# A change to a kernel

A Trainium2 kernel in raw Bass. Each change is traced through the code before it is run; then its result is given, and at the end why.

## The inputs

From the reference program:

~~~python
kernel_name = 'mk_gnn_resnorm_d4_gnn_r16_0a25a1'
~~~

The reference program's inputs, by name, type and shape:

~~~text
x: float32 [3125, 256]
src: int32 [53125]
dst: int32 [53125]
edge_type_3: int32 [53125]
edge_type_8: int32 [53125]
edge_weight: float32 [53125]
node_type_4: int32 [3125]
L0_gnn_W: float32 [256, 256]
L0_gnn_M: float32 [256, 256]
L1_gnn_W0: float32 [256, 256]
L1_gnn_al0: float32 [4, 64]
L1_gnn_ar0: float32 [4, 64]
L1_gnn_b0: float32 [256]
L1_gnn_W1: float32 [256, 256]
L1_gnn_al1: float32 [4, 64]
L1_gnn_ar1: float32 [4, 64]
L1_gnn_b1: float32 [256]
L2_gnn_W_Q: float32 [3, 4, 8, 32, 32]
L2_gnn_W_K: float32 [3, 4, 8, 32, 32]
L2_gnn_W_V: float32 [3, 4, 8, 32, 32]
L2_gnn_W_E: float32 [3, 3, 8, 32, 32]
L2_gnn_mu: float32 [3, 8, 3]
L2_gnn_Wo: float32 [3, 256, 256]
L2_gnn_bo: float32 [3, 256]
L2_gnn_ln1_g: float32 [3, 256]
L2_gnn_ln1_b: float32 [3, 256]
L2_gnn_ln2_g: float32 [3, 256]
L2_gnn_ln2_b: float32 [3, 256]
L2_gnn_w1: float32 [3, 256, 1024]
L2_gnn_b1: float32 [3, 1024]
L2_gnn_w2: float32 [3, 1024, 256]
L2_gnn_b2: float32 [3, 256]
L2_gnn_out_g: float32 [256]
L2_gnn_out_b: float32 [256]
L3_gnn_weight: float32 [8, 8192]
~~~

## The kernel

This version passes the check below. Parts that the changes do not touch are left out, as marked.

~~~python
from collections import namedtuple
from contextlib import ExitStack, contextmanager
import numpy as np
import concourse.bass as bass
from concourse import mybir
F32 = mybir.dt.float32
BF16 = mybir.dt.bfloat16
I32 = mybir.dt.int32
ALU = mybir.AluOpType
ACT = mybir.ActivationFunctionType
AX = mybir.AxisListType
P = 128
N = 3125
D = 256
E = 53125
T = -(-N // P)
NP = T * P
TAIL = N - (T - 1) * P
HD = 8
EP, EJ = 128, 416
RG, RP = 4, 104
SORT_J = 16
# ... lines 23 to 25 left out
PAIRS = (E + 255 * T) // 256
PAIRS += -PAIRS % 8
CH = 2 * PAIRS
BODY = 8
CHS = (E + (P - 1) * T) // P
CHS += -CHS % BODY
NBODY = CHS // BODY
WC = P // HD
NW = CH // WC
NWS = -(-CHS // WC)
REC = 8
F_SRC, F_I3, F_I8, F_W, F_LO, F_DST = range(6)
LG = 4
# ... lines 39 to 42 left out
W8 = D + HD
# ... lines 44 to 49 left out
class Link:
    def __init__(self, eng, sem, idle=None):
        self.idle = idle
        self.eng, self.sem, self.base, self.n, self.i, self.per = eng, sem, 0, 0, None, 0
# ... lines 54 to 57 left out
    def wait(self, at=None):
# ... lines 59 to 66 left out
    def loop(self, count, per):
# ... lines 68 to 72 left out
        self.i, self.n = None, 0
        self.base += count * per
def build(nc, io):
    out = io["out"]
# ... lines 77 to 84 stand in the diff
    keep_ts = nc.dram_tensor("keep_ts", (1, CHS), I32, kind="Internal").ap()
    lo_row_s = nc.dram_tensor("lo_row_s", (1, CHS * P), BF16, kind="Internal").ap()
    keep_lp = nc.dram_tensor("keep_lp", (P, CH), F32, kind="Internal").ap()
    keep_tp = nc.dram_tensor("keep_tp", (1, PAIRS), I32, kind="Internal").ap()
    keep_pen = nc.dram_tensor("keep_pen", (P, NW * (P + 1)), BF16, kind="Internal").ap()
    keep_link = nc.dram_tensor("keep_link", (P, NW * 2 * LH), BF16, kind="Internal").ap()
# ... lines 91 to 93 left out
    def keep(name, shape, dt=F32):
        return outer.enter_context(nc.sbuf_tensor(name, shape, dt))
    iota_row = keep("iota_row", [P, P])
    ident = keep("ident", [P, P])
# ... lines 98 to 100 left out
    X = keep("X", [P, T + 1, D])
    idx3_i = keep("idx3_i", [P, CH], I32)
    map_i = keep("map_i", [P, LG], I32)
    H = keep("H", [P, T, D])
# ... lines 105 to 107 left out
    def stage():
        with nc.cleanup_on_exit():
            with ExitStack() as st:
                class S:
                    def sb(self, name, shape, dt=F32):
                        return st.enter_context(nc.sbuf_tensor(nc.make_name(name, True), shape, dt))
                    def ps(self, name, shape, dt=F32):
                        return st.enter_context(nc.psum_tensor(nc.make_name(name, True), shape, dt))
                    def sem(self, name):
                        return nc.alloc_semaphore(nc.make_name(name, True))
# ... lines 118 to 125 left out
    def bc(ap, axis, n):
        v = ap.unsqueeze(axis)
        shape = list(v.shape)
        shape[axis] = n
        return v.to_broadcast(shape)
# ... lines 131 to 152 left out
    with ExitStack() as sorting:
        def skeep(name, shape, dt=F32):
            return sorting.enter_context(nc.sbuf_tensor(name, shape, dt))
        R = skeep("R", [EP, EJ, REC])
        hi_c = skeep("hi_c", [EP, EJ])
        oh_hi = skeep("oh_hi", [EP, EJ, T], BF16)
        with stage() as s:
            rows_i = s.sb("rows_i", [RP, 4, RG * EP], I32)
            rows = s.sb("rows", [RP, 7, RG * EP])
# ... lines 162 to 236 left out
        with stage() as s:
            oh = s.sb("oh", [EP, 2, SORT_J, P], BF16)
            pc = [s.ps(f"pc{k}", [P, 512]) for k in range(2)]
            s_o, s_m, s_e = (s.sem(n) for n in ("o", "m", "e"))
# ... lines 241 to 269 left out
        with stage() as s:
# ... lines 271 to 280 left out
            below = s.sb("below", [P, 2 * LG, T])
# ... lines 282 to 296 left out
            oh = s.sb("oh", [EP, SORT_J, P], BF16)
# ... lines 298 to 306 left out
            W = s.sb("W", [P, 2, 2, D])
# ... lines 308 to 315 left out
            py = s.ps("py", [P, 512])
# ... lines 317 to 319 left out
            s_tri, s_o, s_t, s_a, s_l, s_v, s_f, s_r, s_go, s_out = (
# ... lines 321 to 325 left out
            with nc.Block() as blk:
# ... lines 327 to 409 left out
                def _(e):
                    def rows(t):
                        e.wait_ge(s_pw, t + 1)
                        nc.scalar.copy(H[:, t, :] if t < T else beyond_h[:, :], pw[:, 0:D]).then_inc(s_ew, 1)
                        e.wait_ge(s_py, t + 1)
                        if t >= 2:
                            e.wait_ge(s_yo[t % 2], 16 * (t // 2))
                        nc.scalar.copy(ys[:, t % 2, :], py[:, 0:D]).then_inc(s_ey, 1)
# ... lines 418 to 436 left out
                def _(e):
                    L = Link(e, s_v)
                    nc.vector.memset(ty_i[:, :], 0).then_inc(s_tz, 1)
                    B = Link(e, s_vp)
# ... lines 441 to 549 left out
    neg_i = keep("neg_i", [P, P])
    def tables(es, pair):
        nw, n, steps_ = (NW, CH, PAIRS) if pair else (NWS, CHS, CHS)
        own = lambda name, shape, dt=F32: es.enter_context(nc.sbuf_tensor(nc.make_name(name, True), shape, dt))
        return Lay(nw, pair, own("tile_", [1, steps_], I32), own("lo_", [P, n]), lo_row_p if pair else lo_row_s,
                   own("pen", [P, nw, P + 1], BF16), own("link", [P, nw, 2 * LH], BF16))
    def tiles_at(engine, table, i, n):
        _, vals = nc.values_load_multi_w_load_instructions(
            table[0:1, bass.ds(i, n)], engines=[engine], min_val=0, max_val=T - 1,
            skip_runtime_bounds_check_because="they come from a minimum with T - 1")
# ... lines 560 to 582 stand in the diff
            tail = scratch[:, scratch.shape[1] - 3 * P:]
            FR, S1 = tail[:, 0:2 * P], tail[:, 2 * P:3 * P]
            F, R = FR[:, 0:P], FR[:, P:2 * P]
            oht = s.sb("oht", [P, LOB, NHALF], BF16)
            scw = s.sb("scw", [P, 2, HD, WC])
            inF, inR, outF, outR = (s.sb(n, [P, 2, LH]) for n in ("inF", "inR", "outF", "outR"))
            colF, colR = (s.sb(n, [P, 32]) for n in ("colF", "colR"))
# ... lines 590 to 606 stand in the diff
            s_lo = [s.sem(f"lo{k}") for k in range(LOB)]
            with nc.Block() as blk:
                @blk.sync
                def _(e):
                    if plus is not None:
                        e.dma_start(bb[:, :], plus[1].unsqueeze(0).to_broadcast([P, D])).then_inc(s_bb, 16)
                    for k in range(2 * nw - (NQ - quads(nw - 1)) // 2):
                        if k >= LOB:
                            e.wait_ge(s_q, 2 * (k - LOB + 1))
                        e.dma_start(oht[:, k % LOB, :], lo_row[:, k * NHALF:(k + 1) * NHALF].to_broadcast([P, NHALF])
                                    ).then_inc(s_lo[k % LOB], 16)
                @blk.gpsimd
# ... lines 619 to 630 stand in the diff
                def _(e):
                    e.sem_inc(s_pp, 2 * NU)
                    def tiles(w):
                        return tiles_at(mybir.EngineType.PE, lay.tile, w * NU, QU * quads(w))
                    def qrows(w, tl, q):
                        e.wait_ge(s_ev, 2 * w + q // 2 + 1)
                        if dots:
                            e.wait_ge(s_mul, w * NQ + q + 1)
                        elif q == 0:
                            e.wait_ge(s_red, w + 1)
                        for c in range(4 * q, 4 * q + 4):
                            tile_ = tl[c // UC]
                            if dots:
                                o = pq[q % 2][:, (c % 4) * D:(c % 4 + 1) * D]
                            else:
                                o = pq[w % 2][:, c * HD:(c + 1) * HD]
                            lhs = oht[:, (2 * w + q // 2) % LOB, (c % 8) * P:(c % 8 + 1) * P]
                            for r in range(3):
                                last = nc.tensor.matmul(o, lhs, Qs[:, bass.ds(tile_, 1), r, :].rearrange("p a d -> p (a d)"),
# ... lines 650 to 668 stand in the diff
                        e.wait_ge(s_ex, w + 1)
                        e.wait_ge(s_oh, 2 * w + 1)
                        first_row = oh[0:1, w % 2, 0, :]
                        nc.tensor.matmul(fac, one_r[:, :], one_r[:, 0:HD], start=True, stop=False)
                        nc.tensor.matmul(fac, first_row, neg_r[:, :], start=False, stop=False)
                        nc.tensor.matmul(fac, first_row, gr[:, :], start=False, stop=True).then_inc(s_fac, 1)
                    def agg(w, n):
                        if n % HU == 0:
                            e.wait_ge(s_oh, 2 * w + n // HU + 1)
                        if n == 0:
                            e.wait_ge(s_ex, w + 1)
                        if dots and n == NU - 1:
                            e.wait_ge(s_mp, w + 1)
                        elif n % QU == 0:
# ... lines 683 to 710 stand in the diff
                        e.wait_ge(s_lo[k % LOB], 16 * (k // LOB + 1))
                        nc.scalar.activation(oht[:, k % LOB, :], oht[:, k % LOB, :], ACT.Abs, scale=-1.0, bias=part_c[:, :]
                                             ).then_inc(s_ac, 1)
                        e.wait_ge(s_ac, k + 1)
                        nc.scalar.activation(oht[:, k % LOB, :], oht[:, k % LOB, :], ACT.Relu, scale=-1.0, bias=1.0
                                             ).then_inc(s_ev, 1)
                    def rows(w, h):
                        e.wait_ge(s_pp, w * NU + HU * (h + 1))
                        for c in range(8 * h, 8 * h + 8):
                            last = nc.scalar.activation(oh[:, w % 2, c, :], iota_row[:, :], ACT.Abs, scale=-1.0,
                                                        bias=lo_s[:, w * WC + c:w * WC + c + 1])
                        last.then_inc(s_ab, 1)
                        e.wait_ge(s_ab, 2 * w + h + 1)
                        half = oh[:, w % 2, 8 * h:8 * h + 8, :]
                        nc.scalar.activation(half, half, ACT.Relu, scale=-1.0, bias=1.0).then_inc(s_oh, 1)
                    def own_share(w):
# ... lines 727 to 755 stand in the diff
                    e.sem_inc(s_mul, 2)
                    e.sem_inc(s_red, 2)
                    e.sem_inc(s_acc, NB)
                    C.do(nc.vector.memset(inF[:, :, :], -BIG))
                    C.do(nc.vector.memset(inR[:, :, :], -BIG))
                    C.wait()
                    c_base, c_per, m_per = C.n, 11, 2
                    flat = lambda a: a.rearrange("p h e -> p (h e)")
                    at_c = lambda a, o: a[:, :, o:o + 2 * WC - 1:2]
                    two = lambda a: a.rearrange("p (h c) -> p h c", h=2)
                    def dot(w, q):
# ... lines 767 to 773 stand in the diff
                        nc.vector.tensor_reduce(scw[:, w % 2, :, 4 * q:4 * q + 4].rearrange("p h c -> p c h"),
                                                prod[:, q % 2, :, :].rearrange("p c (h x) -> p c h x", h=HD),
                                                AX.X, ALU.add).then_inc(s_red, 1)
                    def leaky(w):
                        for q in range(quads(w)):
# ... lines 779 to 785 stand in the diff
                    def residual(t):
                        if t == 0:
                            e.wait_ge(s_bb, 16)
                        nc.vector.tensor_tensor(H[:, t, :], plus[0][:, t, :], bb[:, :], ALU.add)
                    def D1(w):
                        C.base, C.n = c_base + w * c_per, 0
                        e.wait_ge(s_T1, w + 1)
# ... lines 793 to 795 left out
                    def D2(w):
                        C.wait()
                        C.do(nc.vector.transpose(at_c(inF, 2), two(FR[:, P - 1:P + 31])))
                        C.do(nc.vector.transpose(at_c(inR, 2), two(FR[:, P:P + 32])))
                        C.wait(3)
# ... lines 801 to 805 left out
                        C.wait(5)
                        C.do(nc.vector.transpose(two(colF[:, :]), at_c(outF, 1)))
                        C.wait(6)
                        C.do(nc.vector.transpose(two(colR[:, :]), at_c(outR, 3)))
                        C.do(nc.vector.tensor_copy(inF[:, :, 0], outF[:, :, 2 * WC]))
                        C.wait(7)
                        C.do(nc.vector.tensor_tensor_scan(F, pen[:, w, 0:P], sc_t, colF[:, 0:1], ALU.add, ALU.max))
                        C.do(nc.vector.tensor_tensor(dg[:, :], outF[:, :, 1], outR[:, :, 2], ALU.subtract))
                    def D3(w):
                        C.wait(10)
                        nc.vector.tensor_tensor_scan(R[:, ::-1], pen[:, w, 1:P + 1][:, ::-1], F[:, ::-1], colR[:, 0:1],
                                                     ALU.add, ALU.max).then_inc(s_max, 1)
                        C.wait(11)
                        nc.vector.scalar_tensor_tensor(G[:, :, :], bc(dg[:, :], 1, HD // 2), 0.0, mine[:, :, :], ALU.min, ALU.mult
                                                       ).then_inc(s_G, 1)
# ... lines 821 to 828 stand in the diff
                        M.do(nc.vector.tensor_tensor(a[:, D:W8], a[:, D:W8], fac, ALU.mult))
# ... lines 830 to 839 stand in the diff
                            M.wait()
# ... lines 841 to 883 stand in the diff
        with stage() as s:
            ring = s.sb("ring", [P, RB, BP, 2, D])
            oh = s.sb("oh", [P, RB, BODY, P])
            ab = s.sb("ab", [P, 2, BODY, P], BF16)
            pp = [s.ps(f"pp{k}", [P, 512]) for k in range(2 * BP)]
            s_oh, s_p, s_v, s_ab, s_rl, s_go = (s.sem(n) for n in ("oh", "p", "v", "ab", "rl", "go"))
# ... lines 890 to 923 left out
            with nc.Block() as blk:
# ... lines 925 to 1021 left out
                def _(e):
# ... lines 1023 to 1037 left out
                    def step(u, b, i):
# ... lines 1039 to 1046 left out
                        else:
# ... lines 1048 to 1050 left out
                            for c in range(BODY):
                                last = nc.scalar.activation(oh[:, b, c, :], ab[:, b % 2, c, :], ACT.Copy,
                                                            scale=w_s[:, bass.ds(u * BODY + c, 1)])
# ... lines 1054 to 1056 left out
                def _(e):
                    if sort:
# ... lines 1059 to 1098 left out
                        def rows(nw):
                            for k in range(2):
                                at = row_l[:, 0:nw, k, 1:LH - 1].rearrange("o w (c two) -> o w c two", two=2)
                                for n, v in ((0, conn), (1, single)):
                                    L.do(nc.vector.tensor_scalar(at[:, :, :, n], v[:, 0:nw * WC].rearrange("o (w c) -> o w c", c=WC), -BIG,
                                                                 None, ALU.mult))
                            L.wait()
                            e.sem_inc(s_l, 1)
# ... lines 1107 to 1136 left out
                    def step(u, b, i):
                        tl = tiles_at(mybir.EngineType.DVE, tile_, u * BODY, BODY)
# ... lines 1139 to 1146 left out
    KT = 5
    assert T % KT == 0 and NSORT == T + 1
    mv = keep("mv", [P, T, 2])
    WZ = D + 2 * HD
    def z_stage(first, name, Qs):
        src = X if first else H
        ok = lambda t: 0 <= t < T
        with stage() as s:
            W = s.sb("W", [P, 2, WZ])
# ... lines 1156 to 1160 left out
            s_o = [s.sem(f"o{k}") for k in range(3)]
# ... lines 1162 to 1281 left out
    def gnn1(src_i, lay):
        for first, name, plus in ((True, "0", (X, io["L1_gnn_b0"])), (False, "1", (H, io["L1_gnn_b1"]))):
            with ExitStack() as es:
                Qs = es.enter_context(nc.sbuf_tensor(nc.make_name("Qs", True), [P, T, 3, HD], BF16))
# ... lines 1286 to 1288 left out
    NE, HW = 3, D // HD
    KW = (2 + NE) * HW
    HALFS = range(2)
    NR = 8
    FB = 4 * D // P
    HBANKS = [range(0, 3), range(3, 6), range(6, 8)]
    def dense_stage(l, nxt, Qs=None, idx8_i=None, w_s=None, lay=None, lo_s=None, tile_=None):
        front, end = l is not None, nxt is None
        with stage() as s:
# ... lines 1298 to 1300 left out
            s_v, s_xm, s_f, s_xt, s_gm, s_kv, s_q, s_h, s_z, s_q0 = (s.sem(n) for n in (
                "v", "xm", "f", "xt", "gm", "kv", "q", "h", "z", "q0"))
            s_sq = s.sem("sq")
            if front:
# ... lines 1305 to 1308 left out
                rows = s.sb("rows", [P, 8, D])
                bo, b2, g1, c1, g2, c2, og, ob = (rows[:, k, :] for k in range(8))
# ... lines 1311 to 1314 left out
                R1 = s.sb("R1", [P, 4, D])
                st = s.sb("st", [P, 4, 6])
                mva = s.sb("mva", [P, 2, 4, 2])
                rs = s.sb("rs", [P, 2, 4])
                pac = s.ps("pac", [P, 512])
# ... lines 1320 to 1326 stand in the diff
            else:
                rs0 = s.sb("rs0", [P, T])
                r = s.sb("r", [P, T, HD])
                Y = s.sb("Y", [P, 3, D])
                Z = s.sb("Z", [P, 3, D])
                st = s.sb("st", [P, 2, 6])
                s_kx, s_y, s_z0, s_ez, s_va, s_kt = (s.sem(n) for n in ("kx", "y", "z0", "ez", "va", "kt"))
            if not end:
                W = s.sb("W", [P, HD, KW])
# ... lines 1336 to 1343 left out
                kv = room[:, 16 * D:26 * D].rearrange("p (b c h x) -> p b c h x", b=2, h=HD, x=HW)
                s_wp, s_wq, s_mu, s_t, s_e2, s_m2, s_wt = (s.sem(n) for n in ("wp", "wq", "mu", "t", "e2", "m2", "wt"))
                s_o = [s.sem("o0"), s.sem("o1")]
                pt, po = tail[0], tail[1:4]
            else:
                NHS = 5
                W3 = s.sb("W3", [P, 2, NR, P])
                hs = s.sb("hs", [P, NHS, NR, D])
                xx = s.sb("xx", [P, 2, D])
                s_kx, s_w3, s_x, s_x3, s_y, s_fx, s_xx, s_g3, s_cd, s_ca = (
                    s.sem(n) for n in ("kx", "w3", "x", "x3", "y", "fx", "xx", "g3", "cd", "ca"))
                s_kt = s.sem("kt")
                s_ho = [s.sem(f"ho{k}") for k in range(NHS)]
# ... lines 1357 to 1364 left out
                    k0, k1 = kinds(u)
                    c, d = c + k1 - k0, d + (k1 > k0)
                    n_va[u], n_sq[u] = c, d
            with nc.Block() as blk:
# ... lines 1369 to 1385 stand in the diff
                    if not end:
                        for t in range(NT) if not front else ():
                            e.dma_start(WK[t * HW:(t + 1) * HW, :, :],
                                        io["L2_gnn_W_K"][nxt, t, :, :, :].rearrange("h d x -> d h x")).then_inc(s_wp, 16)
                        for t in range(NE) if not front else ():
# ... lines 1391 to 1399 left out
                    else:
# ... lines 1401 to 1406 left out
                        for c in range(4):
                            for h in HALFS:
                                a = io["L3_gnn_weight"].rearrange("r (b i o) -> b i r o", b=HD, i=HW)[4 * h + c]
                                e.dma_start(W3[c * HW:(c + 1) * HW, h, :, c * HW:(c + 1) * HW], a).then_inc(s_w3, 16)
                    if not front:
                        e.dma_start(lay.tile[:, :], keep_tp).then_inc(s_kt, 16)
                        e.dma_start(lay.lo[:, :], keep_lp).then_inc(s_kt, 16)
                        e.dma_start(lay.pen[:, :, :].rearrange("p w e -> p (w e)"), keep_pen).then_inc(s_kt, 16)
                        e.dma_start(lay.link[:, :, :].rearrange("p w e -> p (w e)"), keep_link).then_inc(s_kt, 16)
                    for t in range(T):
                        if not front and t % 5 == 0:
                            e.wait_ge(s_h, t + 5)
                            e.dma_start(keep_x[:, t * D:(t + 5) * D], H[:, t:t + 5, :].rearrange("p t d -> p (t d)")).then_inc(s_kx, 16)
                        if not end:
# ... lines 1421 to 1428 stand in the diff
                            e.dma_start(tab_h.rearrange("(r t p) d -> p r t d", r=NR, p=P)[:, :, t, :], hs[:, t % NHS, :, :]
                                        ).then_inc(s_ho[t % NHS], 16)
                    if not end:
                        e.wait_ge(s_o[0], 32 * ((T + 1) // 2))
                        e.wait_ge(s_o[1], 32 * (T // 2))
# ... lines 1434 to 1439 stand in the diff
                            e.wait_ge(s_ho[k], 16 * (T // NHS))
                @blk.gpsimd
                def _(e):
                    if end:
                        nc.gpsimd.memset(W3[:, :, :, :], 0.0).then_inc(s_z, 1)
                    for u in steps_:
                        if front and ok(u + 1):
# ... lines 1447 to 1452 stand in the diff
                            e.wait_ge(s_xa if front else s_y, t + 1)
                            nc.gpsimd.memset(acc[:, t, :], 0.0)
                        t = u - 8
# ... lines 1456 to 1459 left out
                        if front and ok(t):
# ... lines 1461 to 1465 left out
                            nc.gpsimd.tensor_tensor(R1[:, t % 4, :], H[:, t, :], b2, ALU.add).then_inc(s_r1, 1)
# ... lines 1467 to 1475 left out
                def _(e):
                    def A(t):
# ... lines 1478 to 1485 left out
                    def B(t):
# ... lines 1487 to 1497 left out
                    def C(t):
# ... lines 1499 to 1538 left out
                    def G(t):
# ... lines 1540 to 1717 left out
                def _(e):
                    L = Link(e, s_v)
                    def N(t):
# ... lines 1721 to 1743 left out
                    for u in steps_:
# ... lines 1745 to 1809 left out
                        if front and k1 > k0:
# ... lines 1811 to 1838 left out
                            if end and ok(t3):
# ... lines 1840 to 1843 left out
                                nc.vector.tensor_tensor(X[:, t3, :], X[:, t3, :], H[:, t3, :], ALU.add).then_inc(s_x3, 1)
                                e.wait_ge(s_x3, t3 + 1)
                            if end and ok(te):
                                e.wait_ge(s_h, te + 1)
                        if end and ok(u - 9):
                            H3(u - 9, 2)
    def gnn2(lay):
        for l in range(3):
            with ExitStack() as es:
                Qs = es.enter_context(nc.sbuf_tensor(nc.make_name("Qs", True), [P, T, 3, D], BF16))
                if l == 0:
# ... lines 1855 to 1861 stand in the diff
            w_s = es.enter_context(nc.sbuf_tensor("w_s", [P, CHS], F32))
            lo_s = es.enter_context(nc.sbuf_tensor("lo_s", [P, CHS], F32))
            tile_ = es.enter_context(nc.sbuf_tensor("tile_s", [1, CHS], I32))
            dense_stage(2, None, idx8_i=idx8_i, w_s=w_s, lo_s=lo_s, tile_=tile_)
            sum_edges(idx8_i, tab_h, lo_s, tile_, w_s)
        with stage() as s:
# ... lines 1868 to 1870 left out
            s_v, s_va, s_sq, s_rs, s_x, s_y, s_o = (s.sem(n) for n in ("v", "va", "sq", "rs", "x", "y", "o"))
# ... lines 1872 to 1930 left out
    with ExitStack() as es:
        src_i = es.enter_context(nc.sbuf_tensor("src_i", [P, CHS], I32))
        lay = tables(es, False)
        sum_edges(src_i, tab_y, lay.lo, lay.tile, sort=lay)
# ... lines 1935 to 1957 left out
~~~

## The check

Each version is built for the chip and then run in the instruction-level simulator with its race detector on. The run must end, and the outputs must be finite and agree with the reference within bounds. A version can fail by a data race, a semaphore race, a deadlock, NaN or inf, wrong values, a read of memory that it has not written, or a refusal by the build. The simulator fills memory that was never written with NaN and refuses most reads of bytes that still belong to an earlier tile.

## Change 1, to the kernel above

~~~diff
--- before.py
+++ after.py
@@ -77,8 +77,9 @@
     rec = nc.dram_tensor("rec", ((CHS + 2) * P, REC), F32, kind="Internal").ap()
     tab_y = nc.dram_tensor("tab_y", ((T + 1) * P, D), F32, kind="Internal").ap()
     tab_z = nc.dram_tensor("tab_z", (NP, W8), F32, kind="Internal").ap()
-    tab_kv = nc.dram_tensor("tab_kv", (3 * NP, 2 * D), F32, kind="Internal").ap()
+    tab_kv = nc.dram_tensor("tab_kv", (3 * NP, D + W8), F32, kind="Internal").ap()
     keep_x = nc.dram_tensor("keep_x", (P, T * D), F32, kind="Internal").ap()
+    keep_h = nc.dram_tensor("keep_h", (P, T * D), F32, kind="Internal").ap()
     keep_i8 = nc.dram_tensor("keep_i8", (P, CHS), I32, kind="Internal").ap()
     keep_w = nc.dram_tensor("keep_w", (P, CHS), F32, kind="Internal").ap()
     keep_lo = nc.dram_tensor("keep_lo", (P, CHS), F32, kind="Internal").ap()
@@ -560,23 +561,38 @@
         return vals
     def order(text):
         return [(x[0], int(x[1:] or 0)) for x in text.split()]
-    ORDER_V_DOTS = order("S0 W0 R0 t S1 A0 W1 A1 R1 S2 A2 W2 A3 R2 S3 A4 W3 A5 R3 A6 D1 A7 D2 D3")
-    ORDER_V_SUMS = order("W0 t W1 a0 a1 W2 a2 a3 a4 W3 a5 B a6 L a7 a8 a9 D1 a10 a11 D2 D3 a12 a13 a14 a15")
-    ORDER_T_DOTS = order("l G0 G1 Q2 G2 G3 Q3 G4 G5 N0 G6 C1 G7 N1 C2 C3 C4 C5")
-    ORDER_T_SUMS = order("l G0 G1 N0 G2 G3 N1 G4 C1 G5 G6 N2 G7 N3 C2 C3 C4 C5")
+    ORDER_V_DOTS = order("W0 S0 P6 R0 W1 P7 S1 t D1 A0 R1 D2 A1 W2 D3 A2 S2 W3 R2 A3 S3 A4 R3 A5")
+    ORDER_V_SUMS = order("W0 P12 P13 W1 P14 P15 t D1 A0 A1 D2 A2 W2 D3 A3 A4 A5 W3 B A6 A7 A8 A9 A10 A11 L")
+    ORDER_T_DOTS = order("l C1 G0 Q2 G1 G2 Q3 G3 C2 C3 G4 C4 G5 C5 N0 G6 N1 G7")
+    ORDER_T_SUMS = order("l C1 G0 G1 N0 G2 N1 G3 C2 C3 G4 C4 N2 G5 C5 N3 G6 G7")
     def attend(Qs, heads, row, at_k, idx, table, scratch, lay, plus=None):
         dots = heads == HD
         nw, pen, link, lo_s, lo_row = lay.nw, lay.pen, lay.link, lay.lo, lay.lo_row
         order_v = ORDER_V_DOTS if dots else ORDER_V_SUMS
         order_t = ORDER_T_DOTS if dots else ORDER_T_SUMS
-        RW, LOB = 2 if dots else 4, 3
+        RW, LOB = 4, 3
         NQ, UC = WC // 4, 2 if lay.pair else 1
-        NU, NB = WC // UC, 2 if dots else 4
+        NU, NB = WC // UC, 3 if dots else 5
         QU, HU = NU // NQ, NU // 2
+        NEAR = WC - 4
         quads = lambda w: NQ if lay.pair or w < nw - 1 else NQ // 2
+        count = lambda w: QU * quads(w)
         units = lambda p: range(p * NU // 8, (p + 1) * NU // 8)
         with stage() as s:
-            ring = s.sb("ring", [P, RW, WC, row])
+            if dots:
+                ring = s.sb("ring", [P, NEAR, (RW + 1) * W8])
+                far = H[:, :, :].rearrange("p t d -> p (t d)")[:, 0:(WC - NEAR) * (RW + 1) * W8].rearrange("p (c x) -> p c x", c=WC - NEAR)
+                def span(w, c0, c1, a, b):
+                    o = w % RW * W8
+                    if c1 <= NEAR:
+                        return ring[:, c0:c1, o + a:o + b]
+                    return far[:, c0 - NEAR:c1 - NEAR, o + a:o + b]
+            else:
+                ring = s.sb("ring", [P, RW, WC, row])
+                def span(w, c0, c1, a, b):
+                    return ring[:, w % RW, c0:c1, a:b]
+            def one(w, c, a, b):
+                return span(w, c, c + 1, a, b).rearrange("p c x -> p (c x)")
             oh = scratch[:, 0:2 * WC * P].rearrange("p (b c n) -> p b c n", b=2, c=WC)
             if dots:
                 prod = scratch[:, 2 * WC * P:2 * WC * P + 2 * 4 * D].rearrange("p (k c d) -> p k c d", k=2, c=4)
@@ -590,17 +606,18 @@
             dg = s.sb("dg", [P, 2])
             G = s.sb("G", [P, HD // 2, 2])
             gr = s.sb("gr", [1, HD])
+            facs = s.sb("facs", [P, 2, HD])
             if plus is not None:
                 bb = s.sb("bb", [P, D])
                 s_bb = s.sem("bb")
             pq = [s.ps(f"pq{k}", [P, 4 * D if dots else 512]) for k in range(2)]
             pp = [s.ps(f"pp{k}", [P, 512]) for k in range(NB)]
-            pc = [s.ps(f"pc{k}", [P, 512]) for k in range(2)]
-            sc_t, ex_t, diff = pc[0][:, 0:P], pc[1][:, 0:P], pc[0][:, 2 * P:3 * P]
-            ratio_row, fac = pc[1][0:1, 256:256 + HD], pc[1][:, 264:264 + HD]
-            (s_go, s_oh, s_ev, s_q, s_mul, s_red, s_T1, s_G, s_Gm, s_eg, s_sub, s_exp, s_T4, s_T5, s_fac, s_ex, s_m, s_pp,
+            pc = s.ps("pc", [P, 512])
+            sc_t, diff, ex_t = pc[:, 0:P], pc[:, P:2 * P], pc[:, 2 * P:3 * P]
+            ratio_row, fac = pc[0:1, 3 * P:3 * P + HD], pc[:, 3 * P + HD:3 * P + 2 * HD]
+            (s_go, s_oh, s_ev, s_q, s_mul, s_red, s_T1, s_G, s_Gm, s_eg, s_T5, s_fac, s_fc, s_ex, s_m, s_pp,
              s_acc, s_d, s_ma, s_ab, s_ac, s_max) = (s.sem(n) for n in (
-                 "go", "oh", "ev", "q", "mul", "red", "T1", "G", "Gm", "eg", "sub", "exp", "T4", "T5", "fac", "ex", "m", "pp",
+                 "go", "oh", "ev", "q", "mul", "red", "T1", "G", "Gm", "eg", "T5", "fac", "fc", "ex", "m", "pp",
                  "acc", "d", "ma", "ab", "ac", "max"))
             s_mp = s.sem("mp")
             s_g = [[s.sem(f"g{b}{q}") for q in range(NQ)] for b in range(RW)]
@@ -619,12 +636,17 @@
                 def _(e):
                     for w in range(nw):
                         for q in range(quads(w)):
-                            if w >= RW:
+                            if dots and w >= RW - 1:
+                                e.wait_ge(s_pp, (w + 3 - RW) * NU + QU * (q + 1))
+                            elif w >= RW:
                                 e.wait_ge(s_pp, (w + 2 - RW) * NU + QU * (q + 1))
+                            if dots and w:
+                                e.wait_ge(s_mul, (w - 1) * NQ + q + 3)
+                            if w >= (1 if dots else RW):
                                 e.sem_inc(s_go, 1)
                             for c in range(4 * q, 4 * q + 4):
                                 nc.gpsimd.indirect_dma_start(
-                                    out=ring[:, w % RW, c, :], out_offset=None, in_=table,
+                                    out=one(w, c, 0, row), out_offset=None, in_=table,
                                     in_offset=bass.IndirectOffsetOnAxis(ap=idx[:, w * WC + c:w * WC + c + 1], axis=0)
                                     ).then_inc(s_g[w % RW][q], 16)
                 @blk.tensor
@@ -650,19 +672,19 @@
                                                         start=(r == 0), stop=(r == 2))
                         last.then_inc(s_q, 1)
                     def T1(w):
+                        if w:
+                            e.wait_ge(s_fc, w)
                         e.wait_ge(s_red, ((w + 1) * NQ + 2) if dots else w + 3)
                         nc.tensor.transpose(sc_t, scw[:, w % 2, :, :].rearrange("p h c -> p (h c)"), ident[:, :]).then_inc(s_T1, 1)
                     def below(w):
                         e.wait_ge(s_max, w + 1)
                         nc.tensor.matmul(diff, scw[:, w % 2, :, :].rearrange("p h c -> p (h c)"), ident[:, :], start=True, stop=False)
-                        nc.tensor.matmul(diff, neg_i[:, :], R, start=False, stop=True).then_inc(s_sub, 1)
+                        nc.tensor.matmul(diff, neg_i[:, :], R, start=False, stop=True)
                     def ratio(w):
                         e.wait_ge(s_G, w + 1)
                         nc.tensor.matmul(ratio_row, one_c[:, :], G[:, :, :].rearrange("p k h -> p (k h)"),
                                          start=True, stop=True).then_inc(s_Gm, 1)
-                    def T4(w):
-                        e.wait_ge(s_exp, w + 1)
-                        nc.tensor.transpose(sc_t, S1, ident[:, :]).then_inc(s_T4, 1)
+                    def T5(w):
                         e.wait_ge(s_eg, w + 1)
                         nc.tensor.transpose(ex_t, S1, ident[:, :]).then_inc(s_T5, 1)
                     def factor(w):
@@ -683,28 +705,27 @@
                             e.wait_ge(s_m, w * NQ + n // QU + 1)
                         e.wait_ge(s_acc, w * NU + n + 1)
                         for c in range(UC):
-                            last = nc.tensor.matmul(pp[n % NB][:, 0:W8], oh[:, w % 2, UC * n + c, :], ring[:, w % RW, UC * n + c, 0:W8],
+                            last = nc.tensor.matmul(pp[(w * NU + n) % NB][:, 0:W8], oh[:, w % 2, UC * n + c, :], one(w, UC * n + c, 0, W8),
                                                     start=(c == 0), stop=(c == UC - 1))
                         last.then_inc(s_pp, 1)
                     tl = tiles(0)
                     for q in range(NQ):
                         qrows(0, tl, q)
-                    for w in range(nw):
+                    for r in range(nw + 2):
                         for kind, p in order_t:
-                            if kind == "l" and w + 1 < nw:
-                                tn = tiles(w + 1)
-                            elif kind == "Q" and w:
-                                qrows(w, tl, p)
-                            elif kind == "G" and w:
+                            if kind == "l" and r + 1 < nw:
+                                tn = tiles(r + 1)
+                            elif kind == "Q" and 0 < r < nw:
+                                qrows(r, tl, p)
+                            elif kind == "N" and r + 1 < nw and p < quads(r + 1):
+                                qrows(r + 1, tn, p)
+                            elif kind == "G" and r >= 2:
                                 for n in units(p):
-                                    agg(w - 1, n)
-                            elif kind == "N" and w + 1 < nw and p < quads(w + 1):
-                                qrows(w + 1, tn, p)
-                            elif kind == "C":
-                                (T1, below, ratio, T4, factor)[p - 1](w)
+                                    if n < count(r - 2):
+                                        agg(r - 2, n)
+                            elif kind == "C" and 0 < r <= nw:
+                                (T1, below, ratio, T5, factor)[p - 1](r - 1)
                         tl = tn
-                    for n in range(QU * quads(nw - 1)):
-                        agg(nw - 1, n)
                 @blk.scalar
                 def _(e):
                     def columns(k):
@@ -727,29 +748,40 @@
                         e.wait_ge(s_ex, w + 1)
                         for c in (WC - 2, WC - 1):
                             for h in range(HD):
-                                v = ring[:, w % RW, c, h * HW:(h + 1) * HW]
-                                last = nc.scalar.activation(v, v, ACT.Copy, scale=ring[:, w % RW, c, D + h:D + h + 1])
+                                v = one(w, c, h * HW, (h + 1) * HW)
+                                last = nc.scalar.activation(v, v, ACT.Copy, scale=one(w, c, D + h, D + h + 1))
                         last.then_inc(s_mp, 1)
+                    def weights(w):
+                        e.wait_ge(s_Gm, w + 1)
+                        nc.scalar.activation(S1, diff, ACT.Exp)
+                        nc.scalar.activation(gr[:, :], ratio_row, ACT.Exp).then_inc(s_eg, 1)
+                        e.wait_ge(s_T5, w + 1)
+                        ex = ex_t.rearrange("p (h c) -> p c h", h=HD)
+                        if dots:
+                            nc.scalar.copy(span(w, 0, NEAR, D, W8), ex[:, 0:NEAR, :])
+                            nc.scalar.copy(span(w, NEAR, WC, D, W8), ex[:, NEAR:WC, :]).then_inc(s_ex, 1)
+                        else:
+                            nc.scalar.copy(span(w, 0, WC, D, W8), ex).then_inc(s_ex, 1)
+                    def factors(w):
+                        e.wait_ge(s_fac, w + 1)
+                        nc.scalar.copy(facs[:, w % 2, :], fac).then_inc(s_fc, 1)
                     columns(0)
                     columns(1)
-                    for w in range(nw):
-                        if w + 1 < nw:
-                            columns(2 * w + 2)
-                        if dots and w:
-                            own_share(w - 1)
-                        rows(w, 0)
-                        if quads(w) == NQ:
-                            rows(w, 1)
-                        if w + 1 < nw and quads(w + 1) == NQ:
-                            columns(2 * w + 3)
-                        e.wait_ge(s_sub, w + 1)
-                        nc.scalar.activation(S1, diff, ACT.Exp).then_inc(s_exp, 1)
-                        e.wait_ge(s_Gm, w + 1)
-                        nc.scalar.activation(gr[:, :], ratio_row, ACT.Exp).then_inc(s_eg, 1)
-                        e.wait_ge(s_T5, w + 1)
-                        nc.scalar.copy(ring[:, w % RW, :, D:W8], ex_t.rearrange("p (h c) -> p c h", h=HD)).then_inc(s_ex, 1)
-                    if dots:
-                        own_share(nw - 1)
+                    for r in range(nw + 2):
+                        if r >= 2:
+                            factors(r - 2)
+                        if 0 < r <= nw:
+                            rows(r - 1, 0)
+                        if r + 1 < nw:
+                            columns(2 * r + 2)
+                        if dots and r >= 2:
+                            own_share(r - 2)
+                        if r + 1 < nw and quads(r + 1) == NQ:
+                            columns(2 * r + 3)
+                        if 0 < r <= nw and quads(r - 1) == NQ:
+                            rows(r - 1, 1)
+                        if 0 < r <= nw:
+                            weights(r - 1)
                 @blk.vector
                 def _(e):
                     C, M = Link(e, s_d), Link(e, s_ma)
@@ -767,7 +799,7 @@
                         e.wait_ge(s_g[w % RW][q], 64 * (w // RW + 1))
                         e.wait_ge(s_q, w * NQ + q + 1)
                         e.wait_ge(s_red, w * NQ + q + 1)
-                        nc.vector.tensor_tensor(prod[:, q % 2, :, :], ring[:, w % RW, 4 * q:4 * q + 4, at_k:at_k + D],
+                        nc.vector.tensor_tensor(prod[:, q % 2, :, :], span(w, 4 * q, 4 * q + 4, at_k, at_k + D),
                                                 pq[q % 2][:, :].rearrange("p (c d) -> p c d", c=4), ALU.mult).then_inc(s_mul, 1)
                     def red(w, q):
                         e.wait_ge(s_mul, w * NQ + q + 3)
@@ -779,7 +811,7 @@
                             e.wait_ge(s_g[w % RW][q], 64 * (w // RW + 1))
                         e.wait_ge(s_q, w * NQ + quads(w))
                         sc = scw[:, w % 2, :, :]
-                        nc.vector.tensor_tensor(sc, ring[:, w % RW, :, at_k:at_k + HD].rearrange("p c h -> p h c"),
+                        nc.vector.tensor_tensor(sc, span(w, 0, WC, at_k, at_k + HD).rearrange("p c h -> p h c"),
                                                 pq[w % 2][:, 0:P].rearrange("p (c h) -> p h c", h=HD), ALU.add).then_inc(s_mul, 1)
                         e.wait_ge(s_mul, w + 3)
                         nc.vector.scalar_tensor_tensor(sc, sc, 0.2, sc, ALU.mult, ALU.max).then_inc(s_red, 1)
@@ -821,8 +853,9 @@
                         assert C.n == c_per, C.n
                     def rescale(w, tl):
                         M.base, M.n = w * m_per, 0
-                        e.wait_ge(s_fac, w + 1)
+                        e.wait_ge(s_fc, w + 1)
                         e.wait_ge(s_acc, w * NU + NB)
+                        fac = facs[:, w % 2, :]
                         a = acc[:, bass.ds(tl[0], 1), :].rearrange("p a d -> p (a d)")
                         av = a[:, 0:D].rearrange("p (h x) -> p h x", h=heads)
                         M.do(nc.vector.tensor_tensor(av, av, bc(fac[:, 0:heads], 2, D // heads), ALU.mult))
@@ -830,10 +863,10 @@
                         assert M.n == m_per
                     def weigh(w, q):
                         if q == 0:
-                            e.wait_ge(s_T4, w + 1)
+                            e.wait_ge(s_ex, w + 1)
                         c1 = 4 * q + (2 if dots and q == NQ - 1 else 4)
-                        v = ring[:, w % RW, 4 * q:c1, 0:D].rearrange("p c (h x) -> p c h x", h=heads)
-                        ex = sc_t.rearrange("p (h c) -> p c h", h=HD)[:, 4 * q:c1, 0:heads]
+                        v = span(w, 4 * q, c1, 0, D).rearrange("p c (h x) -> p c h x", h=heads)
+                        ex = span(w, 4 * q, c1, D, D + heads)
                         nc.vector.tensor_tensor(v, v, bc(ex, 3, D // heads), ALU.mult).then_inc(s_m, 1)
                     def add(w, tl, p):
                         if p == 0:
@@ -841,43 +874,35 @@
                         e.wait_ge(s_pp, w * NU + (p + 1 + 2 * NU))
                         e.wait_ge(s_acc, w * NU + (p + NB))
                         a = acc[:, bass.ds(tl[p], 1), :].rearrange("p a d -> p (a d)")
-                        nc.vector.tensor_tensor(a, a, pp[p % NB][:, 0:W8], ALU.add).then_inc(s_acc, 1)
+                        nc.vector.tensor_tensor(a, a, pp[(w * NU + p) % NB][:, 0:W8], ALU.add).then_inc(s_acc, 1)
                     def tiles(w):
                         return tiles_at(mybir.EngineType.DVE, lay.tile, w * NU, QU * quads(w))
-                    for w in range(nw):
+                    for r in range(nw + 2):
+                        b = r - 2
                         for kind, p in order_v:
-                            if kind == "S":
-                                dot(w, p)
-                            elif kind == "R":
-                                red(w, p)
-                            elif kind == "L":
-                                leaky(w)
-                            elif kind == "B":
-                                if w < T:
-                                    residual(w)
-                            elif kind == "D":
-                                (D1, D2, D3)[p - 1](w)
-                            elif w and kind == "t":
-                                tl = tiles(w - 1)
-                                rescale(w - 1, tl)
-                            elif w and kind == "W":
-                                weigh(w - 1, p)
-                            elif w and kind == "A":
-                                for n in units(p):
-                                    add(w - 1, tl, n)
-                            elif w and kind == "a":
-                                add(w - 1, tl, p)
-                    tl = tiles(nw - 1)
-                    rescale(nw - 1, tl)
-                    nq = quads(nw - 1)
-                    for q in range(nq):
-                        weigh(nw - 1, q)
-                        if q:
-                            for n in range(QU * (q - 1), QU * q):
-                                add(nw - 1, tl, n)
-                    for n in range(QU * (nq - 1), QU * nq):
-                        add(nw - 1, tl, n)
-                    e.wait_ge(s_acc, (nw - 1) * NU + QU * nq + NB)
+                            if kind == "S" and r < nw:
+                                dot(r, p)
+                            elif kind == "R" and r < nw:
+                                red(r, p)
+                            elif kind == "L" and r < nw:
+                                leaky(r)
+                            elif kind == "B" and r < T:
+                                residual(r)
+                            elif kind == "D" and 0 < r <= nw:
+                                (D1, D2, D3)[p - 1](r - 1)
+                            elif kind == "W" and b >= 0 and p < quads(b):
+                                weigh(b, p)
+                            elif kind == "P" and b >= 1:
+                                add(b - 1, tl, p)
+                            elif kind == "t" and b >= 0:
+                                tl = tiles(b)
+                                rescale(b, tl)
+                            elif kind == "A" and b >= 0 and p < count(b):
+                                add(b, tl, p)
+                    for kind, p in order_v:
+                        if kind == "P" and p < count(nw - 1):
+                            add(nw - 1, tl, p)
+                    e.wait_ge(s_acc, (nw - 1) * NU + count(nw - 1) + NB)
     RB = 4
     BP = BODY // 2
     def sum_edges(idx, table, lo_s, tile_, w_s=None, sort=None):
@@ -1320,7 +1345,9 @@
                 pbe = s.ps("pbe", [P, 512])
                 ph = [s.ps(f"ph{k}", [P, 512]) for k in range(2)]
                 NG = 4 if end else 2
-                s_bo, s_g2 = s.sem("bo"), s.sem("g2")
+                s_bo, s_g2, s_kh = s.sem("bo"), s.sem("g2"), s.sem("kh")
+                s_hl = [s.sem(f"hl{k}") for k in range(T // KT)]
+                was = keep_x if l == 0 else keep_h
                 (s_wo, s_gb, s_w1, s_w2, s_n, s_ta, s_xa, s_b, s_hb, s_pb, s_va, s_rc, s_l1, s_r1, s_tc, s_xc, s_d, s_ge, s_e,
                  s_pe) = (s.sem(n) for n in ("wo", "gb", "w1", "w2", "n", "ta", "xa", "b", "hb", "pb", "va", "rc", "l1", "r1",
                                              "tc", "xc", "d", "ge", "e", "pe"))
@@ -1369,17 +1396,24 @@
                 @blk.sync
                 def _(e):
                     row = lambda name: io["L2_gnn_" + name][l:l + 1, :]
+                    def back(k):
+                        e.dma_start(H[:, k * KT:(k + 1) * KT, :].rearrange("p t d -> p (t d)"), was[:, k * KT * D:(k + 1) * KT * D]
+                                    ).then_inc(s_hl[k], 16)
                     if front:
                         e.dma_start(bo, row("bo").to_broadcast([P, D])).then_inc(s_bo, 16)
+                        back(0)
                         e.dma_start(Wo[:, :, :], io["L2_gnn_Wo"][l, :, :].rearrange("(h p) m -> p h m", p=P)).then_inc(s_wo, 16)
                         for k, name in ((2, "ln1_g"), (3, "ln1_b"), (1, "b2")):
                             e.dma_start(rows[:, k, :], row(name).to_broadcast([P, D])).then_inc(s_gb, 16)
                         e.dma_start(w1[:, :, :], io["L2_gnn_w1"][l, :, :].rearrange("(h p) m -> p h m", p=P)).then_inc(s_w1, 16)
                         with nc.allow_non_contiguous_dma(reason="1024 words"):
                             e.dma_start(b1[:, :], row("b1").rearrange("o (f p) -> p (o f)", p=P)).then_inc(s_w1, 16)
+                        back(1)
                         e.dma_start(w2[:, :, :], io["L2_gnn_w2"][l, :, :].rearrange("(f p) m -> p f m", p=P)).then_inc(s_w2, 16)
                         for k, name in ((4, "ln2_g"), (5, "ln2_b")):
                             e.dma_start(rows[:, k, :], row(name).to_broadcast([P, D])).then_inc(s_g2, 16)
+                        for k in range(2, T // KT):
+                            back(k)
                         for k, name in ((6, "out_g"), (7, "out_b")):
                             if end:
                                 e.dma_start(rows[:, k, :], io["L2_gnn_" + name].unsqueeze(0).to_broadcast([P, D])).then_inc(s_g2, 16)
@@ -1421,8 +1455,13 @@
                             o = tab_kv.rearrange("(s t p) c -> p s t c", s=NE, p=P)[:, :, t, :]
                             w = kv[:, t % 2, 1:, :, :].rearrange("p c h x -> p c (h x)")
                             e.wait_ge(s_kv, 3 * t + 3)
-                            e.dma_start(o[:, :, 0:D], bc(w[:, 0, :], 1, NE)).then_inc(s_o[t % 2], 16)
-                            e.dma_start(o[:, :, D:2 * D], w[:, 1:, :]).then_inc(s_o[t % 2], 16)
+                            v = kv[:, t % 2, :, :, :].rearrange("p c h x -> p (c h x)")[:, D:D + W8]
+                            e.dma_start(o[:, :, 0:W8], bc(v, 1, NE)).then_inc(s_o[t % 2], 16)
+                            e.dma_start(o[:, :, W8:W8 + D], w[:, 1:, :]).then_inc(s_o[t % 2], 16)
+                            if front and t % KT == KT - 1:
+                                e.wait_ge(s_h, t + 1)
+                                e.dma_start(keep_h[:, (t + 1 - KT) * D:(t + 1) * D],
+                                            H[:, t + 1 - KT:t + 1, :].rearrange("p t d -> p (t d)")).then_inc(s_kh, 16)
                         else:
                             e.wait_ge(s_cd, 2 * t + 2)
                             e.wait_ge(s_ca, 2 * t + 2)
@@ -1434,6 +1473,8 @@
                         if not front:
                             e.wait_ge(s_kx, 16 * (T // 5))
                             e.wait_ge(s_kt, 64)
+                        else:
+                            e.wait_ge(s_kh, 16 * (T // KT))
                     else:
                         e.wait_ge(s_kt, 32)
                         for k in range(NHS):
@@ -1447,6 +1488,8 @@
                             t = u + 1
                             if t == 0:
                                 e.wait_ge(s_bo, 16)
+                            if t % KT == 0:
+                                e.wait_ge(s_hl[t // KT], 16)
                             nc.gpsimd.tensor_tensor(H[:, t, :], H[:, t, :], bo, ALU.add).then_inc(s_hb, 1)
                         t = u - 2
                         if not end and ok(t):
@@ -1855,7 +1898,7 @@
                     dense_stage(None, 0, Qs, lay=lay)
                 else:
                     dense_stage(l - 1, l, Qs)
-                attend(Qs, HD, 2 * D, D, idx3_i, tab_kv, X[:, :, :].rearrange("p t d -> p (t d)"), lay)
+                attend(Qs, HD, D + W8, W8, idx3_i, tab_kv, X[:, :, :].rearrange("p t d -> p (t d)"), lay)
     def gnn3():
         with ExitStack() as es:
             idx8_i = es.enter_context(nc.sbuf_tensor("idx8_i", [P, CHS], I32))
~~~

### Trace

Step 1, hunks in order.
- 77: `tab_kv` rows 512 to 520 words; new DRAM `keep_h`.
- 560: new orders; RW=4 for dots; NB 3/5; `span`, `far` over `H`; `count`.
- 590: `facs`; one PSUM tile `pc`; `s_sub`, `s_exp`, `s_T4` go, `s_fc` comes.
- 619: gather waits on `s_pp`, `s_mul`.
- 650/683: T1 waits `s_fc`; T5; `pp` index; PE rounds 0..nw+1.
- 727: ACT `weights`, `factors`, new rounds.
- 767 to 841: vector uses `span`, `facs`; new rounds, `P`.
- 1320 to 1447: `s_kh`, `s_hl`, `back`, `keep_h` stores, new table layout.
- 1855: row D+W8, at_k W8.

Step 2, numbers. T=25, PAIRS=232, CH=464, NW=29; CHS=440, NWS=28, last sums window has quads=2. Dots: NU=8, QU=2, HU=4. Sums: NU=16, QU=4. PSUM dots: `pq` 2x2 banks, `pp` 3, `pc` 1, total 8. Sums: 2+5+1=8. It fits. Dots ring is 12*1320*4=63360 bytes against 65536 before. Sums grow by `facs`, 64 bytes; the SBUF total cannot be formed. `far` needs 4*1320=5280 words of H's 6400.

Step 3, do the overlapping ring slots collide? Window w starts at w%4*264: V at 0..255, ex at 256..263, K at 264..519, which is the V part of slot w%4+1. Slot 3 ends at 792+520=1312, below 1320. Gather w overwrites K of w-1 (unless w%4 is 0) and, with its own K, V of w-3 (unless w%4 is 3). Its wait `s_mul >= (w-1)*NQ+q+3` with a start of 2 means dot(w-1,q) is done. Its wait `(w + 3 - RW) * NU + QU * (q + 1)` with a start of 16 means, at w=4, q=0, 26: agg(1,0) and agg(1,1). Those are chunks 0..3, exactly quad 0. Quad 3 needs agg(1,7), which waits `s_mp`, so `own_share` is covered. K of w-1, unless w%4 is 0, stops one word before ex of w. Closed by these two waits. Gathers 1 and 2 find no live V, and w=3 puts K in the extra slot 4.

Step 4, `span` bounds: quads 0..2 end at 4, 8, 12 (`c1 <= NEAR`), quad 3 begins at 12, and weigh's 12..14 is far[0:2]. The ex copy is split at 12. Own chunks 14 and 15 are far 2 and 3. No span straddles the two memories.

Step 5, does the single `pc` bank meet two engines at once? T1(w) waits `s_fc >= w`, so ACT has read fac(w-1). Vector reads `sc_t` in D1/D2; the F scan precedes `C.wait(10)` and the R scan raises `s_max`; `below` waits it. ratio raises `s_Gm`; `diff` is earlier on PE, whose matmuls complete in program order (the Trainium skill, TensorE). ACT reads both, then `s_eg`; T5 waits it; ACT copies ex and raises `s_ex`; factor waits that; `factors` raises `s_fc`. Vector no longer touches fac or ex in PSUM. One engine holds the bank at every moment. The start flag clears bits of the whole bank, but the `diff` pair and the `fac` triple are each issued with nothing else of that bank in between, so no open sum is lost.

Step 6, SBUF reuse around that chain. S1 and gr of w+1 are written after `s_Gm`(w+1), later on PE than T5(w) and factor(w). G and R of w+1 follow T1(w+1), later than `ratio(w)` and `below(w)`. scw[r%2] is rewritten in round r; W0 has waited `s_ex` for r-2, after below(r-2). `facs[w%2]` is rewritten at w+2 only after `s_G`(w+2), in vector round w+3, while rescale(w) is in round w+2. `oh` chunk 0, read by factor(w-2) in PE round w-1, is rewritten after agg(w-2,3) of round w. All are ordered.

Step 7, deadlock in dots, round r. PE: T1 needs R3 of round r-1 and factors(r-2), first on ACT. agg(r-2,0) needs adds up to A5 of r-1; n=1 needs P6, n=2 P7, n=3 A0, each issued before what depends on it. Vector S0 needs qrows(r,0), N0 of round r-1, and gather(r,0), agg(r-3,1). Q2 needs S0, Q3 needs S1, both ahead of D1. C2 needs D3, which sits behind A1 and W2 only; agg 1 is before C2. A3 needs G3's unit 3, before C2. A4 needs G4 after C3, whose `s_G` is raised. A5 follows C4, which needs ACT `weights(r-1)`; ACT before that needs aggs of r-3, `s_q` up to 4r+2 (N1 of r-1) and `s_ex` of r-2. N0 needs S2, N1 needs S3. G7 needs A4. No cycle appears.

r=0: of the order kinds only `l`, N and S/R run, window 0's qrows being pre-issued. r=2: P is off because b=0. r=30: b=28, A0..A5, then the tail loop adds P6, P7 with the same `tl`. Final wait 28*8+8+3=235; the adds give 3+232=235.

Step 9, sums. `A` now means one unit. agg(w,n) needs 16w+n-4 adds: n=0 has A11, n=1 P12, n=2 P13, n=3 P14, n=4 P15, n=5 A0, n=7 A2; all precede D3. G4 needs A3, A4; n=15 needs 16w+11, A10. L needs N3 of round r-1. A `pq` bank is rewritten after leaky(w-2) by `s_red >= w+1`. Last window: count 8, A0..A7, no P; final 27*16+8+5=445 = 5+440. `pp[(w*NU+n)%NB]` agrees on PE and vector. Partial leaky reads slot 3's finished window 23 data, finite.

Step 10, `tl` on vector: P comes before `t`, so add(b-1) uses the old list. rescale waits `s_acc >= w*NU+NB`, all earlier adds, after P7/P15. Correct. On PE, Q uses `tl` and N uses `tn`, each for its own window.

Step 11, `H` as scratch. For l=0 `was` is `keep_x`, stored under `s_h` and awaited by `s_kx`. dense(0,1) stores `keep_h`, awaited by 80 on `s_kh`; dense(1,2) both reads and writes it. Chunk k is written after `s_h`, which follows the add that waited `s_hl[k]`; other chunks are disjoint. The raising of `s_h` in a front stage is in left-out lines; the end stage waits it per tile, and `s_kv` is waited first. gpsimd waits `s_hl` at t=0,5,..,20 before the add. Closed as far as printed.

Step 12, table layout. kv half is 5*D: flat D..D+263 is V plus eight K words, finished by `s_kv`. Columns 0..263 and 264..519 cover the row, so no NaN is gathered; ACT overwrites the eight words after dot. Two DMAs per tile keep the `s_o` counts.

Step 13, operands. weigh takes both inputs from SBUF at partition 0; dot has one PSUM input; DMA touches only SBUF and DRAM. Legal.

Step 14. No fault is found. The riskiest access is the gather's K landing in the V part of window w-3, closed by the `(w + 3 - RW)` wait; next the shared `pc` bank, closed by `s_fc`. Left over are unseen `s_h` lines and 64 bytes in the sums stage. The forecast is a pass.

Verdict before the run: it passes the check (chance of passing: 84 in 100).

### Result

The version passed the check. It also gave the right result on a Trainium2 chip.

## Why change 1 passed

A near version failed with a data race:

~~~text
PsumBankConflict: PSUM bank conflict (core 0): Activation READ(pc_14216) and the earlier PE WRITE(pc_14216) both use PSUM bank 7, partitions 0-31, and nothing orders them: the earlier instruction is PE instruction #2199 and engine Activation is only synchronized with PE instructions through #2198.
Prior Instruction I-16842 :  PE Matmult wait:S[G_14224]>=1 out=[dt.float32@pc_14216_set+384:[[512, 1], [1, 8]]] in=[dt.float32@G_14205_set:[[8, 128], [1, 8]], dt.float32@one_c_set:[[1, 128], [1, 1]]] start_tensor_calc=True stop_tensor_calc=True tile_size=(128, 32) tile_position=(0, 0)  update:S[Gm_14225]++1
[cut]
~~~

From that version to this one (the hunks that bear on the fault; 3 others are left out):

~~~diff
--- before.py
+++ after.py
@@ -672,4 +673,6 @@
                         last.then_inc(s_q, 1)
                     def T1(w):
+                        if w:
+                            e.wait_ge(s_fc, w)
                         e.wait_ge(s_red, ((w + 1) * NQ + 2) if dots else w + 3)
                         nc.tensor.transpose(sc_t, scw[:, w % 2, :, :].rearrange("p h c -> p (h c)"), ident[:, :]).then_inc(s_T1, 1)
@@ -677,5 +680,5 @@
                         e.wait_ge(s_max, w + 1)
                         nc.tensor.matmul(diff, scw[:, w % 2, :, :].rearrange("p h c -> p (h c)"), ident[:, :], start=True, stop=False)
-                        nc.tensor.matmul(diff, neg_i[:, :], R, start=False, stop=True).then_inc(s_sub, 1)
+                        nc.tensor.matmul(diff, neg_i[:, :], R, start=False, stop=True)
                     def ratio(w):
                         e.wait_ge(s_G, w + 1)
@@ -683,8 +686,8 @@
                                          start=True, stop=True).then_inc(s_Gm, 1)
                     def T5(w):
-                        e.wait_ge(s_exp, w + 1)
+                        e.wait_ge(s_eg, w + 1)
                         nc.tensor.transpose(ex_t, S1, ident[:, :]).then_inc(s_T5, 1)
                     def factor(w):
-                        e.wait_ge(s_eg, w + 1)
+                        e.wait_ge(s_ex, w + 1)
                         e.wait_ge(s_oh, 2 * w + 1)
                         first_row = oh[0:1, w % 2, 0, :]
@@ -750,7 +753,6 @@
                         last.then_inc(s_mp, 1)
                     def weights(w):
-                        e.wait_ge(s_sub, w + 1)
-                        nc.scalar.activation(S1, diff, ACT.Exp).then_inc(s_exp, 1)
                         e.wait_ge(s_Gm, w + 1)
+                        nc.scalar.activation(S1, diff, ACT.Exp)
                         nc.scalar.activation(gr[:, :], ratio_row, ACT.Exp).then_inc(s_eg, 1)
                         e.wait_ge(s_T5, w + 1)
@@ -761,7 +763,12 @@
                         else:
                             nc.scalar.copy(span(w, 0, WC, D, W8), ex).then_inc(s_ex, 1)
+                    def factors(w):
+                        e.wait_ge(s_fac, w + 1)
+                        nc.scalar.copy(facs[:, w % 2, :], fac).then_inc(s_fc, 1)
                     columns(0)
                     columns(1)
                     for r in range(nw + 2):
+                        if r >= 2:
+                            factors(r - 2)
                         if 0 < r <= nw:
                             rows(r - 1, 0)
@@ -847,6 +854,7 @@
                     def rescale(w, tl):
                         M.base, M.n = w * m_per, 0
-                        e.wait_ge(s_fac, w + 1)
+                        e.wait_ge(s_fc, w + 1)
                         e.wait_ge(s_acc, w * NU + NB)
+                        fac = facs[:, w % 2, :]
                         a = acc[:, bass.ds(tl[0], 1), :].rearrange("p a d -> p (a d)")
                         av = a[:, 0:D].rearrange("p (h x) -> p h x", h=heads)
~~~

The likeliest place to break is the single PSUM tile `pc`, which holds `sc_t`, `diff`, `ex_t`, `ratio_row` and `fac` in one bank. The deciding rule comes from the PSUM skill page: different engines must be ordered per bank and quadrant, even at disjoint addresses. The message applies it to bank 7.

The near version raised `s_sub` on the second `diff` matmul, and `weights` read `diff` after it. PE could then still be writing `ratio_row`. The message names that write: offset 384, waiting for G, incrementing Gm, instruction #2199. ACT was ordered only through #2198, likely the `s_sub` matmul. The reader is the Exp of `diff`: the other two reads of `pc` by ACT wait for `s_Gm` and `s_T5`, which PE raises with or after that write.

Now `weights` first waits `e.wait_ge(s_Gm, w + 1)`. PE completes matmuls in program order, so that covers both `diff` matmuls and the ratio.

The other waits keep the turns: T5 waits `s_eg` (both Exps read), `factor` waits `s_ex` (ex copied out), and `T1` waits `s_fc` (fac copied to `facs`). Without them, pairs such as T5 against the read of `ratio_row` would be open likewise; not run separately. The former kernel kept `diff` in `pc[0]` and `ratio_row` in `pc[1]`, so the early read of `diff` was in another bank than the ratio write.

The trace in hindsight. The forecast was right. Step 5 decided it, following `s_max`, `s_Gm`, `s_eg`, `s_ex` and `s_fc` round the bank. Step 3 closed the overlapping ring slots: 26 less the start of 16 gives 10, which is window 0's eight units and window 1's first two.

Step 7 is false in "behind A1 and W2 only": in `ORDER_V_DOTS`, D3 also follows W0, P6, P7, `t`, A0 and R1, among others. Their waits are met earlier, so no cycle follows.

Step 11 rested on left-out lines for `s_h` in a front stage. Step 5's account of D1 and D2 also touches unprinted lines. The result settles these in the checker, as well as the unformed SBUF total; the chip gave right values.

To carry over. When PSUM tiles are merged into one bank, list every engine's read and write of that bank in issue order and check that each change of engine waits for the last access of the other, not just for the operand it needs.
